# Self-attention: the denominator's move, store and broadcast DMAs go from the Activation queue to the SP queue, with new refill times for the Q/K/V buffers

A Trainium2 kernel in raw Bass, reviewed for correctness before it was run.

## The reference

~~~python
import numpy as np
import jax
import jax.numpy as jnp
def _softmax(x, axis=-1):
    return jax.nn.softmax(x, axis=axis)
def _gelu(x):
    return jax.nn.gelu(x, approximate=True)
def _silu(x):
    return jax.nn.silu(x)
def _sigmoid(x):
    return jax.nn.sigmoid(x)
def _layernorm(x, axis=-1, eps=1e-05):
    m = jnp.mean(x, axis=axis, keepdims=True)
    v = jnp.var(x, axis=axis, keepdims=True)
    return (x - m) / jnp.sqrt(v + eps)
def _scatter_add(tgt, idx, src, axis=0):
    return tgt.at[idx].add(src)
def _segment_sum(src, seg, n):
    return jax.ops.segment_sum(src, seg, n)
kernel_name = 'mk_decoder_postln_d1_seqx_r2_e2dfc6'
def setup_inputs(seed: int=0):
    np.random.seed(seed)
    _w = jnp.asarray
    def _rec_inputs():
        import jax
        import jax.numpy as jnp
        _rk = jax.random.key(seed)
        x = 7.22e-05 + 1 * jax.random.normal(jax.random.fold_in(_rk, 1), (2, 2048, 512), jnp.float32)
        _lenS = 2048 - jax.random.randint(jax.random.fold_in(_rk, 7), (2,), 0, max(1, 2048 // 4) + 1, jnp.int32)
        _lenS2 = 77 - jax.random.randint(jax.random.fold_in(_rk, 8), (2,), 0, max(1, 77 // 4) + 1, jnp.int32)
        _ctx_1024P = jax.random.normal(jax.random.fold_in(_rk, 11), (2, 16, 512), jnp.float32)
        _ctx_1024c = jax.random.dirichlet(jax.random.fold_in(_rk, 511), 0.3 * jnp.ones((16,), jnp.float32), (2, 77))
        _ctx_1024t = jnp.einsum('bsk,bkd->bsd', _ctx_1024c, _ctx_1024P)
        _ctx_1024t = _ctx_1024t * jax.lax.rsqrt(jnp.mean(jnp.square(_ctx_1024t)) + 1e-12) * 0.953939
        ctx_1024 = 4.13588e-05 + 0.999923 * (_ctx_1024t + 0.3 * jax.random.normal(jax.random.fold_in(_rk, 611), (2, 77, 512), jnp.float32))
        _validS = jnp.arange(2048)[None, :] < _lenS[:, None]
        _validS2 = jnp.arange(77)[None, :] < _lenS2[:, None]
        _causal = jnp.tril(jnp.ones((2048, 2048), dtype=bool))
        mask_Bx1x1xS2_ff0 = jnp.where(jnp.ones((2, 1, 1, 77), dtype=bool), 0.0, -1000000000.0).astype(jnp.float32)
        return (x, ctx_1024, mask_Bx1x1xS2_ff0)
    x, ctx_1024, mask_Bx1x1xS2_ff0 = _rec_inputs()
    def _L0_attn_setup():
        import jax, jax.numpy as jnp
        import numpy as np
        B, T, D, H = (2, 1024, 512, 16)
        key = jax.random.key(seed)
        k0, k1, k2, k3 = jax.random.split(key, 4)
        s = 0.02
        return {'x': jax.random.normal(k0, (B, T, D), dtype=jnp.float32), 'Wqkv': jax.random.normal(k1, (3 * D, D), dtype=jnp.float32) * s, 'Wout': jax.random.normal(k2, (D, D), dtype=jnp.float32) * s, 'bout': jax.random.normal(k3, (D,), dtype=jnp.float32) * s}
    _L0_attn_all = _L0_attn_setup()
    _L0_attn_in = {k: v for k, v in _L0_attn_all.items() if k in ('Wqkv', 'Wout', 'bout')}
    del _L0_attn_all
    def _L0_xattn_setup():
        import jax, jax.numpy as jnp
        import numpy as np
        D_MODEL = 512
        NUM_HEADS = 16
        HEAD_DIM = D_MODEL // NUM_HEADS
        NEG = -1000000000.0
        def _split_heads(x):
            B, S, _ = x.shape
            return x.reshape(B, S, NUM_HEADS, HEAD_DIM).transpose(0, 2, 1, 3)
        key = jax.random.key(seed)
        ks = jax.random.split(key, 12)
        B, S = (4, 1024)
        scale = 1.0 / np.sqrt(D_MODEL)
        return {'q': jax.random.normal(ks[0], (B, S, D_MODEL), jnp.float32), 'k': jax.random.normal(ks[1], (B, S, D_MODEL), jnp.float32), 'v': jax.random.normal(ks[2], (B, S, D_MODEL), jnp.float32), 'mask': jnp.zeros((B, 1, 1, S), jnp.float32), 'Wq': jax.random.normal(ks[3], (D_MODEL, D_MODEL), jnp.float32) * scale, 'bq': jnp.zeros((D_MODEL,), jnp.float32), 'Wk': jax.random.normal(ks[4], (D_MODEL, D_MODEL), jnp.float32) * scale, 'bk': jnp.zeros((D_MODEL,), jnp.float32), 'Wv': jax.random.normal(ks[5], (D_MODEL, D_MODEL), jnp.float32) * scale, 'bv': jnp.zeros((D_MODEL,), jnp.float32), 'Wo': jax.random.normal(ks[6], (D_MODEL, D_MODEL), jnp.float32) * scale, 'bo': jnp.zeros((D_MODEL,), jnp.float32)}
    _L0_xattn_all = _L0_xattn_setup()
    _L0_xattn_in = {k: v for k, v in _L0_xattn_all.items() if k in ('Wq', 'bq', 'Wk', 'bk', 'Wv', 'bv', 'Wo', 'bo')}
    del _L0_xattn_all
    def _L0_ffn_setup():
        import jax, jax.numpy as jnp
        import numpy as np
        D_MODEL = 512
        D_FF = 2048
        N_EXPERTS = 8
        D_EXPERT = D_FF // N_EXPERTS
        TOP_K = 2
        LB_WEIGHT = 0.01
        B, S = (4, 1024)
        def _top_k_softmax(logits, k):
            vals, _ = jax.lax.top_k(logits, k)
            thresh = vals[..., -1:]
            masked = jnp.where(logits >= thresh, logits, -jnp.inf)
            return jax.nn.softmax(masked, axis=-1)
        key = jax.random.key(seed)
        ks = jax.random.split(key, 8)
        x = jax.random.normal(ks[0], (B, S, D_MODEL), dtype=jnp.float32)
        w1 = jax.random.normal(ks[1], (N_EXPERTS, D_MODEL, D_EXPERT), dtype=jnp.float32) * (1.0 / np.sqrt(D_MODEL))
        b1 = jnp.zeros((N_EXPERTS, D_EXPERT), dtype=jnp.float32)
        w2 = jax.random.normal(ks[2], (N_EXPERTS, D_EXPERT, D_MODEL), dtype=jnp.float32) * (1.0 / np.sqrt(D_EXPERT))
        b2 = jnp.zeros((N_EXPERTS, D_MODEL), dtype=jnp.float32)
        centroids = jax.random.normal(ks[3], (N_EXPERTS, D_MODEL), dtype=jnp.float32) * 0.02
        w_route = jax.random.normal(ks[4], (N_EXPERTS, D_MODEL), dtype=jnp.float32) * (1.0 / np.sqrt(D_MODEL))
        return {'x': x, 'w1': w1, 'b1': b1, 'w2': w2, 'b2': b2, 'centroids': centroids, 'w_route': w_route}
    _L0_ffn_all = _L0_ffn_setup()
    _L0_ffn_in = {k: v for k, v in _L0_ffn_all.items() if k in ('w1', 'b1', 'w2', 'b2', 'centroids', 'w_route')}
    del _L0_ffn_all
    return {'x': x, 'ctx_1024': ctx_1024, 'mask_Bx1x1xS2_ff0': mask_Bx1x1xS2_ff0, 'L0_attn_Wqkv': _L0_attn_in['Wqkv'], 'L0_attn_Wout': _L0_attn_in['Wout'], 'L0_attn_bout': _L0_attn_in['bout'], 'L0_xattn_Wq': _L0_xattn_in['Wq'], 'L0_xattn_bq': _L0_xattn_in['bq'], 'L0_xattn_Wk': _L0_xattn_in['Wk'], 'L0_xattn_bk': _L0_xattn_in['bk'], 'L0_xattn_Wv': _L0_xattn_in['Wv'], 'L0_xattn_bv': _L0_xattn_in['bv'], 'L0_xattn_Wo': _L0_xattn_in['Wo'], 'L0_xattn_bo': _L0_xattn_in['bo'], 'L0_ffn_w1': _L0_ffn_in['w1'], 'L0_ffn_b1': _L0_ffn_in['b1'], 'L0_ffn_w2': _L0_ffn_in['w2'], 'L0_ffn_b2': _L0_ffn_in['b2'], 'L0_ffn_centroids': _L0_ffn_in['centroids'], 'L0_ffn_w_route': _L0_ffn_in['w_route']}
def reference(x, ctx_1024, mask_Bx1x1xS2_ff0, L0_attn_Wqkv, L0_attn_Wout, L0_attn_bout, L0_xattn_Wq, L0_xattn_bq, L0_xattn_Wk, L0_xattn_bk, L0_xattn_Wv, L0_xattn_bv, L0_xattn_Wo, L0_xattn_bo, L0_ffn_w1, L0_ffn_b1, L0_ffn_w2, L0_ffn_b2, L0_ffn_centroids, L0_ffn_w_route):
    import jax
    import jax.numpy as jnp
    def _L0_attn_ref(x, Wqkv, Wout, bout):
        import jax, jax.numpy as jnp
        import numpy as np
        B, T, D, H = (2, 1024, 512, 16)
        b, t, d = x.shape
        h = H
        dh = d // h
        qkv = x @ Wqkv.T
        q, k, v = jnp.split(qkv, 3, axis=-1)
        def merge_heads(z):
            return z.reshape(b, t, h, dh).transpose(0, 2, 1, 3)
        q, k, v = map(merge_heads, (q, k, v))
        scale = dh ** (-0.5)
        dots = jnp.einsum('bhid,bhjd->bhij', q, k) * scale
        causal_mask = jnp.triu(jnp.ones((t, t), dtype=bool), 1)
        dots = jnp.where(causal_mask, -jnp.inf, dots)
        attn = jax.nn.softmax(dots, axis=-1)
        out = jnp.einsum('bhij,bhjd->bhid', attn, v)
        out = out.transpose(0, 2, 1, 3).reshape(b, t, d)
        return out @ Wout.T + bout
    def _L0_xattn_ref(q, k, v, mask, Wq, bq, Wk, bk, Wv, bv, Wo, bo):
        import jax, jax.numpy as jnp
        import numpy as np
        D_MODEL = 512
        NUM_HEADS = 16
        HEAD_DIM = D_MODEL // NUM_HEADS
        NEG = -1000000000.0
        def _split_heads(x):
            B, S, _ = x.shape
            return x.reshape(B, S, NUM_HEADS, HEAD_DIM).transpose(0, 2, 1, 3)
        qh = _split_heads(q @ Wq + bq)
        kh = _split_heads(k @ Wk + bk)
        vh = _split_heads(v @ Wv + bv)
        scores = jnp.einsum('bhqd,bhkd->bhqk', qh, kh) / jnp.sqrt(jnp.asarray(HEAD_DIM, jnp.float32))
        attn = jax.nn.softmax(scores + mask * NEG, axis=-1)
        out = jnp.einsum('bhqk,bhkd->bhqd', attn, vh)
        B, H, Sq, Dh = out.shape
        out = out.transpose(0, 2, 1, 3).reshape(B, Sq, H * Dh)
        return out @ Wo + bo
    def _L0_ffn_ref(x, w1, b1, w2, b2, centroids, w_route):
        import jax, jax.numpy as jnp
        import numpy as np
        D_MODEL = 512
        D_FF = 2048
        N_EXPERTS = 8
        D_EXPERT = D_FF // N_EXPERTS
        TOP_K = 2
        LB_WEIGHT = 0.01
        B, S = (4, 1024)
        def _top_k_softmax(logits, k):
            vals, _ = jax.lax.top_k(logits, k)
            thresh = vals[..., -1:]
            masked = jnp.where(logits >= thresh, logits, -jnp.inf)
            return jax.nn.softmax(masked, axis=-1)
        eps = 1e-12
        x_norm = x / jnp.maximum(jnp.linalg.norm(x, axis=-1, keepdims=True), eps)
        c_norm = centroids / jnp.maximum(jnp.linalg.norm(centroids, axis=-1, keepdims=True), eps)
        cos_scores = jnp.einsum('bsd,ed->bse', x_norm, c_norm)
        route_scores = jnp.einsum('bsd,ed->bse', x, w_route)
        logits = cos_scores + route_scores
        gates = _top_k_softmax(logits, TOP_K)
        h = jax.nn.gelu(jnp.einsum('bsd,edh->bseh', x, w1) + b1, approximate=False)
        expert_out = jnp.einsum('bseh,ehd->bsed', h, w2) + b2
        out = jnp.einsum('bse,bsed->bsd', gates, expert_out)
        return out
    x = _layernorm(x + _L0_attn_ref(x, L0_attn_Wqkv, L0_attn_Wout, L0_attn_bout), axis=-1)
    x = _layernorm(x + _L0_xattn_ref(x, ctx_1024, ctx_1024, mask_Bx1x1xS2_ff0, L0_xattn_Wq, L0_xattn_bq, L0_xattn_Wk, L0_xattn_bk, L0_xattn_Wv, L0_xattn_bv, L0_xattn_Wo, L0_xattn_bo), axis=-1)
    x = _layernorm(x + _L0_ffn_ref(x, L0_ffn_w1, L0_ffn_b1, L0_ffn_w2, L0_ffn_b2, L0_ffn_centroids, L0_ffn_w_route), axis=-1)
    return x
_drawn_inputs = setup_inputs
def setup_inputs(seed=0):
    import zlib
    import numpy as np
    out = dict(_drawn_inputs(seed))
    spreads = {'L0_xattn_bq': (0.0, 0.1),
     'L0_xattn_bk': (0.0, 0.1),
     'L0_xattn_bv': (0.0, 0.1),
     'L0_xattn_bo': (0.0, 0.1),
     'L0_ffn_b1': (0.0, 0.1),
     'L0_ffn_b2': (0.0, 0.1)}
    factors = {}
    for name, (base, spread) in spreads.items():
        noise = np.random.default_rng([zlib.crc32(name.encode()), seed]).standard_normal(out[name].shape)
        drawn = base * np.exp(spread * noise) if base else spread * noise
        out[name] = jnp.asarray(drawn.astype(out[name].dtype))
    for name, factor in factors.items():
        out[name] = (out[name] * factor).astype(out[name].dtype)
    return out
~~~

## The kernel before

This version failed with a semaphore race:

~~~text
SemaphoreRace: Activation (I-4482) increments semaphore 157:inv_loaded from 64 to 80 and is not ordered after Pool (I-2478)'s wait for it >= 64, which can be met by Activation (I-4377) (incremented it to 64) and also by this update: on hardware the wait may pass after either.
~~~

Parts that the change does not touch are left out, as marked.

~~~python
from contextlib import ExitStack
import concourse.bass as bass
from concourse import mybir
F32, F16, BF16 = mybir.dt.float32, mybir.dt.float16, mybir.dt.bfloat16
ALU, ACT, AX = mybir.AluOpType, mybir.ActivationFunctionType, mybir.AxisListType
B, T, D, H, DH = 2, 2048, 512, 16, 32
S2 = 77
E, DE = 8, 256
N = B * T
P = 128
KT = D // P
HG = P // DH
NG = H // HG
CH = 512
NC = N // CH
CPB = T // CH
TT = CH // P
FT = E * DE // P
EPS = 1e-5
NEG = -1e9
XS = 32.0
WS = 512.0
UN = 1.0 / (XS * WS)
QK = XS * XS
MASKED = -1e30
TERMS = ((0, 0), (1, 0), (0, 1))
class Count:
    def __init__(self, nc, stack, name, per):
        self.sem, self.per = stack.enter_context(nc.semaphore(name)), per
# ... lines 30 to 33 left out
def sems(nc, stack, name, n):
    return [stack.enter_context(nc.semaphore(f"{name}{s}")) for s in range(n)]
# ... lines 36 to 41 left out
def project(nc, S, xT, wqkvT, ctxT, wk, wv, woutT, wq, wo, w1, w2, centroids, routeT, smalls, bk, bv,
            q_parts, k_parts, v_rows, w_parts, k_blocks, v_ctx):
    OT = 2 * KT
    PER = OT + TT
    NB, NQ, NV, NU = 8, 4, 2, 2
    RAWS = 2
    KVC = B * S2
# ... lines 49 to 55 left out
    NP = len(pieces)
    KEEP = sum(dst is not None for _, dst, _ in pieces)
    SLOTS = [(u, o) for u in range(NC - 1) for o in (2, 6)]
    PIECE_AT = {SLOTS[n]: n for n in range(NP)}
    CTX, CENT = 4, 5
    ITEMS = []
# ... lines 62 to 67 left out
    NUMBER = {item: n for n, item in enumerate(ITEMS)}
# ... lines 69 to 71 left out
    with ExitStack() as stack:
        sb = lambda *a: stack.enter_context(nc.sbuf_tensor(*a))
        sem = lambda name: stack.enter_context(nc.semaphore(name))
# ... lines 75 to 91 left out
        prod = stack.enter_context(nc.psum_tensor("prod", [P, NB, CH], F32))
# ... lines 93 to 107 left out
        def piece_parts(n):
            dst = pieces[n][1]
            return dst if dst is not None else [cut[:, n % RAWS, s] for s in range(2)]
        @block.sync
        def _(sp):
# ... lines 113 to 123 left out
            def store_piece(n):
                if pieces[n][2] is not None:
                    sp.wait_ge(piece_lo, n + 1)
                    sp.dma_start(w_parts[pieces[n][2]], cut[:, n % RAWS]).then_inc(cut_stored[n % RAWS], 16)
# ... lines 128 to 140 left out
            for u in range(NC):
                for o in range(OT):
# ... lines 143 to 148 left out
                    n = PIECE_AT.get((u, o - 1))
                    if n is not None:
                        store_piece(n)
                        if n + RAWS < NP:
# ... lines 153 to 177 left out
            for a in range(RAWS):
                sp.wait_ge(cut_stored[a], 16 * sum(p[2] is not None and n % RAWS == a for n, p in enumerate(pieces)))
            sp.wait_ge(kv_stored, 32)
            sp.wait_ge(small_loaded, 16 * len(smalls))
# ... lines 182 to 192 left out
        def _(act):
# ... lines 194 to 202 left out
            def split_piece(n):
                act.wait_ge(raw_loaded[n % RAWS], 16 * (n // RAWS + 1))
                done = sum(p[2] is not None and k % RAWS == n % RAWS for k, p in enumerate(pieces[:n]))
                if pieces[n][2] is not None and done:
                    act.wait_ge(cut_stored[n % RAWS], 16 * done)
                nc.scalar.activation(piece_parts(n)[0], raw[:, n % RAWS], ACT.Copy, scale=WS).then_inc(piece_hi, 1)
# ... lines 209 to 212 left out
            for u in range(NC):
# ... lines 214 to 227 left out
                if u == CTX:
                    act.wait_ge(cleared, 1)
                    act.wait_ge(ctx_loaded, 48)
                    for g in range(NG):
                        n = NUMBER["key", u, g]
                        act.wait_ge(prod_ready, n + 1)
                        for h in range(HG):
                            rows = slice(h * DH, (h + 1) * DH)
                            last = nc.scalar.activation(
                                blocks[rows, :, g, h * S2:(h + 1) * S2],
# ... lines 238 to 328 left out
                        for t in range(KT):
                            last = nc.tensor.matmul(bank[:, 0:KVC], raw_k[:, t * D + g * P:t * D + (g + 1) * P],
                                                    ctx[:, t], start=(t == 0), stop=(t == KT - 1))
                        last.then_inc(prod_ready, 1)
                    for b in range(B):
                        bank = product(NUMBER["val", u, b])
                        for t in range(KT):
                            last = nc.tensor.matmul(bank[0:S2], ctx[:, t, b * S2:(b + 1) * S2],
                                                    raw_v[:, t * D:(t + 1) * D], start=(t == 0), stop=(t == KT - 1))
                        last.then_inc(prod_ready, 1)
                if u == CENT:
                    pe.wait_ge(consts, 3)
                    pe.wait_ge(cent_ready, 1)
                    bank = product(NUMBER["cent", u, 0])
                    for t in range(KT):
                        last = nc.tensor.transpose(bank[:, t * E:(t + 1) * E], cent[:, t * P:(t + 1) * P],
                                                   S["ident"][0:E, 0:E])
                    last.then_inc(prod_ready, 1)
def self_attention(nc, S, x_rows, q_parts, k_parts, v_rows, o_parts, inv_rows):
    NR = 3 * DH
    NM = NR + 2
    GROUPS = B * NG
    LAPS = GROUPS // 2
    KU = [(c, kt) for c in range(CPB) for kt in range((c + 1) * TT)]
    VU = [(c, kt, h) for c, kt in KU for h in range(HG)]
    AUX = []
    LATER = 4
    for c in range(CPB):
        items = [("max", c, (j, h, s)) for j in range(TT) for h in range(HG) for s in range(c + 1)]
        AUX += items[:LATER] + [("rows", c - 1, None)] * (c > 0) + items[LATER:]
    AUX.append(("rows", CPB - 1, None))
    LAST_MAX = [max(n for n, x in enumerate(AUX) if x[:2] == ("max", c)) for c in range(CPB)]
    NKU, NVU, NAUX = len(KU), len(VU), len(AUX)
    POOLED = [[n for n, (k, kt) in enumerate(KU) if k == c and (kt >= c * TT or kt % 3 != 2)]
              for c in range(CPB)]
    ADDS = [n for tiles in POOLED for n in tiles[1:]]
    NP = 5
    RING = 3
    VALUES, SUMS = 4, 6
    TOTALS = 8
    TAKEN = VALUES + 1, TOTALS + 1
    DEN_MOVED = TAKEN[1] + 1
    INVERTED = DEN_MOVED + 8
    INV_STORED = INVERTED + 2
    INV_LOADED = INV_STORED + 6
    SCALED = INV_LOADED + 8
    UPPER = SCALED + 8
    LOWER = UPPER + 3
    STORED = LOWER + 2
    TAIL = STORED + 1
    REFILLED = [TAIL + 20 * c for c in range(CPB)]
    READY = 6
    SCALE = DH ** -0.5 / QK
    LAST_TILE = [max(n for n, k in enumerate(KU) if k[0] == c) for c in range(CPB)]
    CHUNK_OF = {t: c for c, t in enumerate(LAST_TILE)}
    def schedule():
        off = lambda c, kt: max(kt - c * TT, 0) * P
        steps = [0.06 + 0.6 * (CH - off(c, kt)) / CH for c, kt, _ in VU]
        busy = [0.0] * NVU
        for t in LAST_TILE:
            busy[(t * HG + HG - 1 + INVERTED) % NVU] += 0.2
        cost = []
        for what, c, unit in AUX:
            if what == "rows":
                cost.append(1.0 if c < CPB - 1 else 2.0)
            else:
                j, _, s = unit
                cost.append(0.06 + 0.53 * (1.0 if s < c else (j + 1) / TT))
        rate = (sum(cost) + sum(busy)) / sum(steps)
        ends = [sum(cost[:n + 1]) for n in range(NAUX)]
        spent = [sum(rate * a - b for a, b in zip(steps[:u], busy[:u])) for u in range(NVU + 1)]
        def done(u, lead):
            t = spent[u % NVU] + lead + (u // NVU) * ends[-1]
            laps, rest = divmod(t, ends[-1])
            return int(laps) * NAUX + sum(e <= rest + 1e-9 for e in ends)
        lead = 0.0
        starts = [min(n for n, v in enumerate(VU) if v[0] == c) for c in range(CPB)]
        turns = [n for n, x in enumerate(AUX) if x[0] == "rows"]
        while any(done(starts[c] - READY, lead) <= turns[c] for c in range(CPB)):
            lead += 0.2
        most = 0
        out = []
        for u in range(NVU + 1):
            most = max(most, done(u, lead))
            out.append(most)
        out[NVU] = out[0] + NAUX
        return out
    DONE = schedule()
    def done_by(p):
        return DONE[p % NVU] + p // NVU * NAUX
    def before(n, ring, per):
        k = n % per
        return n - ring if k >= ring else n - k - 1 - (per - 1 - k) % ring
    def adds_upto(k):
        return k // NKU * len(ADDS) + sum(
            max(sum(n <= k % NKU for n in tiles[1:]), tiles[0] <= k % NKU) for tiles in POOLED if tiles)
    def laps(engine, step):
        for s in range(TAIL):
            step(0, s, 0, None)
        with engine.Fori(0, LAPS - 1) as i:
            for s in range(TAIL, TAIL + 2 * NVU):
                step(i, s, None, None)
        for s in range(TAIL, TAIL + 2 * NVU):
            step(LAPS - 1, s, None, 2 * NVU)
    def unit_at(s, lag, first, end):
        p = s - lag
        return None if (first is not None and p < first) or (end is not None and p >= end) else p
    def tile_at(s, lag, first, end):
        p = unit_at(s, lag, first, end)
        return p // HG if p is not None and p % HG == HG - 1 else None
    def chunk_at(s, lag, first, end):
        k = tile_at(s, lag, first, end)
        return k // NKU * CPB + CHUNK_OF[k % NKU] if k is not None and k % NKU in CHUNK_OF else None
    AHEAD = AUX.index(("rows", 0, None)) + 10
    def aux_at(s, first, end):
        if first is not None:
            reached = [AHEAD + (done_by(TAIL) - AHEAD) * n // TAIL for n in (s, s + 1)]
        else:
            reached = done_by(s), done_by(s + 1)
        return [n for n in range(*reached) if end is None or n < 2 * NAUX]
    with ExitStack() as stack:
        sb = lambda *a: stack.enter_context(nc.sbuf_tensor(*a))
        ps = lambda *a: stack.enter_context(nc.psum_tensor(*a))
# ... lines 452 to 455 left out
        total = sb("total", [P, 2, HG, CH], F32)
        ones = sb("ones", [P, DH], F32)
        ident_f = sb("ident_f", [P, P], F32)
        ident = sb("ident_bf", [P, P], BF16)
# ... lines 460 to 464 left out
        o_raw = sb("o_raw", [P, 2, CH], F32)
        den = sb("den", [P, 2, CH], F32)
        inv_small = sb("inv_small", [P, 2, CH // DH], F32)
        inv = sb("inv", [P, 2, CH], F32)
        o_sb = sb("o_sb", [P, CH], F32)
        o_out = sb("o_out", [P, 2, 2, CH], F16)
# ... lines 471 to 474 left out
        made, const_ready, factors_ready = (stack.enter_context(nc.semaphore(s)) for s in
# ... lines 476 to 480 left out
        den_moved, inv_stored, inv_loaded = (stack.enter_context(nc.semaphore(s)) for s in
                                             ("den_moved", "inv_stored", "inv_loaded"))
        st_ready = Count(nc, stack, "st_ready", 2 * NVU)
        exp_done = Count(nc, stack, "exp_done", 2 * NVU)
        pv_done = Count(nc, stack, "pv_done", 2 * NKU)
        den_ready = Count(nc, stack, "den_ready", 2 * CPB)
        o_taken = Count(nc, stack, "o_taken", 2 * CPB)
        den_taken = Count(nc, stack, "den_taken", 2 * CPB)
        added = Count(nc, stack, "added", 2 * len(ADDS))
        s_ready = Count(nc, stack, "s_ready", 2 * NAUX)
        s_read = Count(nc, stack, "s_read", 2 * NAUX)
        max_ready = Count(nc, stack, "max_ready", 2 * CPB)
        upper_ready = Count(nc, stack, "upper_ready", 2 * CPB)
        recips = Count(nc, stack, "recips", 2 * CPB)
        scaled = Count(nc, stack, "scaled", 2 * CPB)
        o_hi_done = Count(nc, stack, "o_hi_done", 2 * CPB)
# ... lines 497 to 499 left out
        def _(pool):
# ... lines 501 to 512 left out
            pool.wait_ge(const_ready, 2)
            nc.gpsimd.memset(k_pair[0][NR:NM], QK).then_inc(factors_ready, 1)
            pool.wait_ge(factors_ready, 1)
            nc.gpsimd.memset(k_pair[1][NR:NM], QK).then_inc(factors_ready, 1)
            pool.wait_ge(factors_ready, 2)
            added.lead(pool)
            scaled.lead(pool)
            split_done.lead(pool)
            def step(i, s, first, end):
                k = tile_at(s, 1, first, end)
                if k is not None and k % NKU in ADDS:
                    c, n = KU[k % NKU][0], adds_upto(k) - 1
                    starts = k % NKU == POOLED[c][1]
                    pool.wait_ge(exp_done.sem, exp_done.at(i, HG * k + HG - 1))
                    off = max(KU[k % NKU][1] - c * TT, 0) * P
                    summed = total[:, c % 2]
                    if starts:
                        pool.wait_ge(den_ready.sem, den_ready.at(i, k // NKU * CPB + c - 2))
                        other = probs[:, (k // NKU * NKU + POOLED[c][0]) % NP]
                    else:
                        pool.wait_ge(added.sem, added.at(i, n - 1))
                        other = summed
                    last = nc.gpsimd.tensor_tensor(summed[:, :, off:], other[:, :, off:], probs[:, k % NP, :, off:],
                                                   ALU.add)
                    if starts and off:
                        last = nc.gpsimd.tensor_copy(summed[:, :, 0:off], other[:, :, 0:off])
                    last.then_inc(added.sem, 1)
                c = chunk_at(s, SCALED, first, end)
                if c is not None:
                    pool.wait_ge(inv_loaded, 16 * (2 * CPB * i + c + 1))
                    pool.wait_ge(split_done.sem, split_done.at(i, c - 1))
                    nc.gpsimd.tensor_tensor(o_sb[:], o_raw[:, c % 2], inv[:, c % 2],
                                            ALU.mult).then_inc(scaled.sem, 1)
                c = chunk_at(s, LOWER, first, end)
                if c is not None:
                    pool.wait_ge(o_hi_done.sem, o_hi_done.at(i, c))
                    nc.gpsimd.tensor_tensor(o_out[:, c % 2, 1], o_sb[:], o_out[:, c % 2, 0],
                                            ALU.subtract).then_inc(split_done.sem, 1)
            laps(pool, step)
        @block.sync
        def _(sp):
            def load(g, a, c):
                b, f = g // NG, (g % NG) * P
                cols = bass.ds(b * T + c * CH, CH)
                for rows, parts, order in ((k_pair[a][:, :, c * CH:(c + 1) * CH], k_parts, (0, 0, 1)),
                                           (q_pair[a][:, c], q_parts, (0, 1, 0))):
                    for r, part in enumerate(order):
                        sp.dma_start(rows[r * DH:(r + 1) * DH],
                                     parts[part, bass.ds(f, P), cols].rearrange("(h p) n -> p h n", p=DH)).then_inc(
                                         qk_loaded[a][c], 16)
                if c == 0:
                    sp.dma_start(v_sb[a][:], v_rows[bass.ds(b * T, T), bass.ds(f, P)].rearrange(
                        "(t p) f -> p t f", p=P)).then_inc(v_loaded[a], 16)
            def turn(i, n):
                c = n // NAUX * CPB + AUX[n % NAUX][1]
                sp.wait_ge(s_read.sem, s_read.at(i, n))
                for part in range(2):
                    sp.dma_start(q_pair[c // CPB % 2][NR + part:NR + part + 1, c % CPB].rearrange("a h n -> a (h n)"),
                                 max_rows[:, c % 2, part]).then_inc(rows_moved[c % 2], 16)
            def step(i, s, first, end):
                for n in aux_at(s, first, end):
                    if AUX[n % NAUX][0] == "rows":
                        turn(i, n)
                if end is not None and s == TAIL:
                    for a in range(2):
                        sp.wait_ge(o_stored[a], stored_at(CPB * (LAPS - 1)))
                    load_rows(sp, S, x_rows, o_parts, 0)
                for c in range(CPB):
                    k = tile_at(s, REFILLED[c], first, end)
                    if k is not None and k % NKU == NKU - 1 and (end is None or k < 0):
                        sp.wait_ge(pv_done.sem, pv_done.at(i, k))
                        load(2 * i + k // NKU + 2, k // NKU % 2, c)
                c = chunk_at(s, STORED, first, end)
                if c is not None:
                    sp.wait_ge(split_done.sem, split_done.at(i, c))
                    g = 2 * i + c // CPB
                    b, f = g // NG, (g % NG) * P
                    sp.dma_start(o_parts[:, bass.ds(f, P), bass.ds(b * T + c % CPB * CH, CH)].rearrange(
                        "s p n -> p s n"), o_out[:, c % 2]).then_inc(o_stored[c % 2], 16)
            start_stored(sp, o_stored, rows_moved)
            for c in range(CPB):
                load(0, 0, c)
            for n in range(AHEAD):
                if AUX[n][0] == "rows":
                    turn(0, n)
            for c in range(CPB):
                if REFILLED[c] <= TAIL:
                    load(1, 1, c)
            laps(sp, step)
            for a in range(2):
                sp.wait_ge(o_stored[a], stored_at(CPB * LAPS))
                sp.wait_ge(rows_moved[a], stored_at(2 * CPB * LAPS))
        @block.scalar
        def _(act):
            exp_done.lead(act)
            o_taken.lead(act)
            den_taken.lead(act)
            o_hi_done.lead(act)
            upper_ready.lead(act)
            def upper(i, n):
                k = n // NAUX * CPB + AUX[n % NAUX][1]
                slot = n % (2 * NAUX) % RING
                act.wait_ge(s_ready.sem, s_ready.at(i, n))
                act.wait_ge(rows_moved[k % 2], stored_at(2 * (CPB * i + k // 2)))
                nc.scalar.activation(max_rows[:, k % 2, 0], s_ps[0:HG * TT, slot, 0:P], ACT.Copy,
                                     scale=-1.0 / QK).then_inc(upper_ready.sem, 1)
            def step(i, s, first, end):
                for n in aux_at(s, first, end):
                    if AUX[n % NAUX][0] == "rows":
                        upper(i, n)
                p = unit_at(s, 0, first, end)
                if p is not None:
                    c, kt, h = VU[p % NVU]
                    off = max(kt - c * TT, 0) * P
                    k = p // HG
                    act.wait_ge(st_ready.sem, st_ready.at(i, p))
                    if h == 0:
                        act.wait_ge(pv_done.sem, pv_done.at(i, k - NP))
                        act.wait_ge(added.sem, added.at(i, adds_upto(k - NP) - 1))
                    nc.scalar.activation(probs[:, k % NP, h, off:], st_ps[:, p % (2 * NVU) % RING, off:], ACT.Exp,
                                         scale=SCALE).then_inc(exp_done.sem, 1)
                c = chunk_at(s, TAKEN[0], first, end)
                if c is not None:
                    act.wait_ge(pv_done.sem, pv_done.at(i, c // CPB * NKU + LAST_TILE[c % CPB]))
                    act.wait_ge(scaled.sem, scaled.at(i, c - 2))
                    nc.scalar.activation(o_raw[:, c % 2], o_ps[:], ACT.Copy).then_inc(o_taken.sem, 1)
                c = chunk_at(s, TAKEN[1], first, end)
                if c is not None:
                    act.wait_ge(den_ready.sem, den_ready.at(i, c))
                    nc.scalar.activation(den[:, c % 2], den_ps[:], ACT.Copy, scale=1.0 / XS).then_inc(den_taken.sem, 1)
                c = chunk_at(s, DEN_MOVED, first, end)
                if c is not None:
                    act.wait_ge(den_taken.sem, den_taken.at(i, c))
                    act.dma_start(inv_small[:, c % 2], den[0:P:DH, c % 2]).then_inc(den_moved, 16)
                c = chunk_at(s, INV_STORED, first, end)
                if c is not None:
                    act.wait_ge(recips.sem, recips.at(i, c))
                    act.dma_start(inv_rows[c % 2].rearrange("h (a b) -> (h a) b", b=CH // DH),
                                 inv_small[:, c % 2]).then_inc(inv_stored, 16)
                c = chunk_at(s, INV_LOADED, first, end)
                if c is not None:
                    act.wait_ge(inv_stored, 16 * (2 * CPB * i + c + 1))
                    act.dma_start(inv[:, c % 2], inv_rows[c % 2].rearrange("h (a n) -> h a n", a=1).broadcast_to(
                        [HG, DH, CH])).then_inc(inv_loaded, 16)
                c = chunk_at(s, UPPER, first, end)
                if c is not None:
                    act.wait_ge(scaled.sem, scaled.at(i, c))
                    act.wait_ge(o_stored[c % 2], stored_at(CPB * i + c // 2))
                    nc.scalar.activation(o_out[:, c % 2, 0], o_sb[:], ACT.Copy).then_inc(o_hi_done.sem, 1)
            for n in range(AHEAD):
                if AUX[n][0] == "rows":
                    upper(0, n)
            laps(act, step)
        @block.vector
        def _(dve):
            for count in (s_read, max_ready, recips):
                count.lead(dve)
            def aux(i, n):
                what, c, unit = AUX[n % NAUX]
                slot = n % (2 * NAUX) % RING
                k = n // NAUX * CPB + c
                dve.wait_ge(s_ready.sem, s_ready.at(i, n))
                if what == "rows":
                    dve.wait_ge(upper_ready.sem, upper_ready.at(i, k))
                    nc.vector.scalar_tensor_tensor(max_rows[:, k % 2, 1], s_ps[0:HG * TT, slot, 0:P], -1.0 / QK,
                                                   max_rows[:, k % 2, 0], ALU.mult,
                                                   ALU.subtract).then_inc(s_read.sem, 1)
                    return
                j, h, s = unit
                width = CH if s < c else (j + 1) * P
                nc.vector.reduce_max(seg_max[:, k % 2, h, j, s:s + 1], s_ps[:, slot, 0:width], AX.X).then_inc(s_read.sem, 1)
                if n % NAUX == LAST_MAX[c]:
                    dve.wait_ge(s_read.sem, s_read.at(i, n))
                    nc.vector.reduce_max(row_max[:], seg_max[:, k % 2, :, :, 0:c + 1], AX.X).then_inc(max_ready.sem, 1)
            def step(i, s, first, end):
                for n in aux_at(s, first, end):
                    aux(i, n)
                c = chunk_at(s, INVERTED, first, end)
                if c is not None:
                    dve.wait_ge(den_moved, 16 * (2 * CPB * i + c + 1))
                    nc.vector.reciprocal(inv_small[:, c % 2], inv_small[:, c % 2]).then_inc(recips.sem, 1)
            for n in range(AHEAD):
                aux(0, n)
            laps(dve, step)
        @block.tensor
        def _(pe):
            for count in (st_ready, pv_done, den_ready, s_ready):
                count.lead(pe)
            def aux(i, n):
                what, c, unit = AUX[n % NAUX]
                k = n // NAUX * CPB + c
                slot, a = n % (2 * NAUX) % RING, k // CPB % 2
                pe.wait_ge(s_read.sem, s_read.at(i, before(n, RING, 2 * NAUX)))
                if what == "rows":
# ... lines 707 to 721 left out
            def scores(i, p):
# ... lines 723 to 734 left out
                last.then_inc(st_ready.sem, 1)
            heads = [slice(h * DH, (h + 1) * DH) for h in range(HG)]
            def values(i, k):
                c, kt = KU[k % NKU]
# ... lines 739 to 750 left out
            def sums(i, k):
# ... lines 752 to 755 left out
                if opens:
                    pe.wait_ge(den_taken.sem, den_taken.at(i, k // NKU * CPB + c - 1))
                for h, out in enumerate(heads):
                    last = nc.tensor.matmul(den_ps[out, :], ones[:], probs[:, k % NP, h], start=opens, stop=False)
                last.then_inc(pv_done.sem, 1)
            def totals(i, c):
                opens = all(n in POOLED[c % CPB] for n, (x, _) in enumerate(KU) if x == c % CPB)
                if opens:
                    pe.wait_ge(den_taken.sem, den_taken.at(i, c - 1))
                pe.wait_ge(added.sem, added.at(i, adds_upto(c // CPB * NKU + LAST_TILE[c % CPB]) - 1))
                for h, out in enumerate(heads):
                    last = nc.tensor.matmul(den_ps[out, :], ones[:], total[:, c % 2, h], start=opens, stop=True)
                last.then_inc(den_ready.sem, 1)
            def step(i, s, first, end):
                p = unit_at(s, 0, first, end)
                if p is not None:
                    scores(i, p)
                todo = aux_at(s, first, end)
                for n in todo[:1]:
                    aux(i, n)
                k = tile_at(s, VALUES, first, end)
                if k is not None:
                    values(i, k)
                k = tile_at(s, SUMS, first, end)
                if k is not None:
                    sums(i, k)
                c = chunk_at(s, TOTALS, first, end)
                if c is not None:
                    totals(i, c)
                for n in todo[1:]:
# ... lines 786 to 795 left out
def chains(nc, W, S, weights, x_rows, o_parts, mask, k_blocks, v_ctx, out):
    KS = HG * S2
    SCALE = DH ** -0.5
    USES = (["dve"] * TT + ["dve"] * TT + ["act"] * KT + ["dve"] * (TT * NG)
# ... lines 800 to 802 left out
    AT_S = AT_Q + KT
    AT_PV = AT_S + TT * NG
    AT_O = AT_PV + (HG + 1) * NG
    AT_TURN = [AT_PV + max(g * (HG + 1) - 1, 0) for g in range(NG)]
    AT_VAL = [AT_TURN[g + 1] + HG for g in range(NG - 1)] + [AT_O - 1]
    AT_T2 = AT_O + TT
    AT_R = AT_T2 + TT
    AT_G = AT_R + 1
    NUSE, CB, FB = len(USES), 4, 4
    UNITS = []
# ... lines 813 to 815 left out
    NUNIT = len(UNITS)
    F_USES = ["act" if kind == "hidden" else "dve" for kind, _, _ in UNITS]
    assert 2 * NUSE % CB == 0 and 2 * NUNIT % FB == 0
    PLAN = [("out", 1), ("norm1", 2), ("turn1", 3), ("query", 1), ("scores0", 3), ("scores1", 7), ("scores2", 7),
            ("scores3", 6), ("probs0", 0), ("probs1", 1), ("pv0", 1), ("probs2", 0), ("pv1", 1), ("probs3", 0),
            ("pv2", 3), ("pv3", 1), ("out2", 6), ("norm2", 3), ("turn2", 2), ("route", 4), ("gate", 0)]
    STAGES, FILL = zip(*PLAN)
    assert sum(FILL) == NUNIT
    FROM = [sum(FILL[:n]) for n in range(len(FILL))]
    LOOPED = (NC - 2) // 2
# ... lines 826 to 833 left out
    with ExitStack() as stack:
        sb = lambda *a: stack.enter_context(nc.sbuf_tensor(*a))
# ... lines 836 to 846 left out
        cps = stack.enter_context(nc.psum_tensor("cps", [P, CB, CH], F32))
        fps = stack.enter_context(nc.psum_tensor("fps", [P, FB, CH], F32))
        def count(name, per):
            return Count(nc, stack, name, 2 * per)
        def sem(name):
            return stack.enter_context(nc.semaphore(name))
# ... lines 853 to 938 left out
        def _(pool):
            lead(pool, (biased, rooted, probs_ready, norm_rooted), (rooted3,))
            def add_row(row, c):
                nc.gpsimd.tensor_tensor(x1[:], x1[:], row[:].rearrange("p (a n) -> p a n", a=1).broadcast_to(
                    [P, TT, D]), ALU.add).then_inc(c.sem, 1)
            def root(var, c, width):
                nc.gpsimd.tensor_tensor(var, var, power[:, 0:width], ALU.pow).then_inc(c.sem, 1)
            def chain(i, u, stage):
# ... lines 947 to 954 left out
                elif stage.startswith("scores"):
                    at_end = int(stage[-1])
                    for j in ([at_end - 1] if at_end else []) + ([at_end] if at_end == TT - 1 else []):
                        pool.wait_ge(inverted.sem, at(inverted, i, u, j))
                        nc.gpsimd.tensor_tensor(soft[:, j], soft[:, j], ssum[:, j, :].rearrange(
                            "p (h a) -> p h a", a=1).broadcast_to([P, H, S2]), ALU.mult).then_inc(probs_ready.sem, 1)
                elif stage == "out2":
                    pool.wait_ge(varied.sem, at(varied, i, u, 1))
# ... lines 963 to 1023 left out
        def _(dve):
# ... lines 1025 to 1058 left out
            def softmax_start(i, u, j):
                for g in range(NG):
                    bank = wait_product(i, u, AT_S + j * NG + g)
                    nc.vector.scalar_tensor_tensor(
                        soft[:, j, g * HG:(g + 1) * HG], bank[:, 0:KS].rearrange("p (h s) -> p h s", h=HG), SCALE,
                        mask_sb[:].rearrange("p (a s) -> p a s", a=1).broadcast_to([P, HG, S2]), ALU.mult,
                        ALU.add).then_inc(dve_read.sem, 1)
                dve.wait_ge(dve_read.sem, at(dve_read, i, u, nth(USES, AT_S + j * NG + NG - 1)))
                nc.vector.reduce_max(smax[:, j], soft[:, j], AX.X).then_inc(smaxed.sem, 1)
                dve.wait_ge(smaxed.sem, at(smaxed, i, u, j))
                nc.vector.tensor_tensor(soft[:, j], soft[:, j], smax[:, j].rearrange("p (h a) -> p h a", a=1)
                                        .broadcast_to([P, H, S2]), ALU.subtract).then_inc(shifted.sem, 1)
            def softmax_end(i, u, j):
                dve.wait_ge(exped.sem, at(exped, i, u, j))
# ... lines 1073 to 1075 left out
            def chain(i, u, stage):
# ... lines 1077 to 1118 left out
                elif stage == "route":
# ... lines 1120 to 1122 left out
                    bank = wait_product(i, u, AT_R)[:, 0:TT * 2 * E].rearrange("p (j n) -> p j n", j=TT)
                    wide = lambda a: a.rearrange("p (j a) -> p j a", a=1).broadcast_to([P, TT, E])
                    nc.vector.scalar_tensor_tensor(weight[:], bank[:, :, 0:E], UN, wide(rnorm[:]), ALU.mult,
                                                   ALU.mult).then_inc(routed.sem, 1)
# ... lines 1127 to 1133 left out
                    for r, step in ((0, 4), (half, 7)):
# ... lines 1135 to 1138 left out
                        nc.vector.tensor_tensor(chosen[:, r:r + half], logit[:, r:r + half],
                                                top[:, r:r + half, 1:2].broadcast_to([P, half, E]),
                                                ALU.is_ge).then_inc(routed.sem, 1)
                    dve.wait_ge(routed.sem, at(routed, i, u, 7))
                    nc.vector.tensor_tensor(logit[:], logit[:], top[:, :, 0:1].broadcast_to([P, TT, E]),
                                            ALU.subtract).then_inc(routed.sem, 1)
                elif stage == "gate":
# ... lines 1146 to 1151 left out
                    dve.wait_ge(routed.sem, at(routed, i, u, 11))
                    wide = gsum[:].rearrange("p (j a) -> p j a", a=1).broadcast_to([P, TT, E])
                    nc.vector.tensor_tensor(gates[:], weight[:], wide, ALU.mult).then_inc(routed.sem, 1)
                    nc.vector.scalar_tensor_tensor(gates_un[p][:], weight[:], UN, wide, ALU.mult,
# ... lines 1156 to 1185 left out
        def _(pe):
# ... lines 1187 to 1208 left out
            def chain(i, u, stage):
# ... lines 1210 to 1253 left out
                elif stage.startswith("pv"):
# ... lines 1255 to 1257 left out
                    for h in range(HG):
                        f = (g * HG + h) * DH
                        last = nc.tensor.matmul(bank[h * DH:(h + 1) * DH], vals[:, f:f + DH], turned(g)[:, h],
                                                start=True, stop=True)
                    last.then_inc(c_ready.sem, 1)
# ... lines 1263 to 1291 left out
def layer(nc, x_rows, xT, ctxT, mask, wqkvT, woutT, bout, wq, bq, wk, bk, wv, bv, wo, bo, w1, b1, w2, b2, centroids,
          routeT, out):
    dram = lambda name, shape, dt: nc.dram_tensor(name, shape, dt).ap()
    q_parts, k_parts, o_parts = (dram(n, [2, D, N], F16) for n in ("q_parts", "k_parts", "o_parts"))
    v_rows = dram("v_rows", [N, D], F32)
    inv_rows = dram("inv_rows", [2, HG, CH], F32)
    w_parts = dram("w_parts", [2 * KT, P, 2, KT * D], F16)
    k_blocks, v_ctx = dram("k_blocks", [B, P, NG * HG * S2], F32), dram("v_ctx", [B, S2, D], F32)
    with ExitStack() as stack:
        S = lasting(nc, stack)
        smalls = [(S["bout_bc"][:], bout.partition_broadcast(P)), (S["bo_bc"][:], bo.partition_broadcast(P)),
                  (S["bq_sb"][:], bq), (S["b1_sb"][:], b1), (S["b2_sb"][:], b2)]
        project(nc, S, xT, wqkvT, ctxT, wk, wv, woutT, wq, wo, w1, w2, centroids, routeT, smalls, bk, bv,
                q_parts, k_parts, v_rows, w_parts, k_blocks, v_ctx)
        self_attention(nc, S, x_rows, q_parts, k_parts, v_rows, o_parts, inv_rows)
        second_half(nc, S, x_rows, o_parts, mask, w_parts, k_blocks, v_ctx, out)
def lasting(nc, stack):
    S = {}
    for name, shape, dt in (("x1", [P, TT, D], F32), ("oT", [P, 2, KT, CH], F16), ("ident", [P, P], F32),
                            ("power", [P, H], F32), ("bout_bc", [P, D], F32), ("bo_bc", [P, D], F32),
                            ("bq_sb", [P, KT], F32), ("b1_sb", [P, FT], F32), ("b2_sb", [E, D], F32)):
        S[name] = stack.enter_context(nc.sbuf_tensor("keep_" + name, shape, dt))
    for name, shape in (("wout_p", [P, KT, D]), ("wq_p", [P, KT, D]), ("wo_p", [P, KT, D]),
                        ("route_p", [P, KT, 2 * E])):
        S[name] = [stack.enter_context(nc.sbuf_tensor(f"{name}_{s}", shape, F16)) for s in ("hi", "lo")]
    for name in ("x_loaded", "oT_loaded"):
        S[name] = stack.enter_context(nc.semaphore("half_" + name))
    return S
def second_half(nc, S, x_rows, o_parts, mask, w_parts, k_blocks, v_ctx, out):
    with ExitStack() as stack:
        W = dict(S)
        def resident(name, shape, dt):
            W[name] = stack.enter_context(nc.sbuf_tensor(name, shape, dt))
        for name, shape in (("w1_p", [P, KT, E * DE]), ("w2_p", [P, FT, D])):
            W[name] = [stack.enter_context(nc.sbuf_tensor(f"{name}_{s}", shape, F16)) for s in ("hi", "lo")]
        resident("work", [P, 2, TT * D], F32)
        for name, shape, dt in (("x2", [P, TT, D], F32), ("x2T", [P, 2, KT, CH], F16)):
            W[name] = [stack.enter_context(nc.sbuf_tensor(f"{name}_{a}", shape, dt)) for a in range(2)]
# ... lines 1330 to 1337 left out
_INPUTS = ["x", "ctx_1024", "mask_Bx1x1xS2_ff0", "L0_attn_Wqkv", "L0_attn_Wout", "L0_attn_bout", "L0_xattn_Wq",
           "L0_xattn_bq", "L0_xattn_Wk", "L0_xattn_bk", "L0_xattn_Wv", "L0_xattn_bv", "L0_xattn_Wo", "L0_xattn_bo",
           "L0_ffn_w1", "L0_ffn_b1", "L0_ffn_w2", "L0_ffn_b2", "L0_ffn_centroids", "L0_ffn_w_route"]
def kernel(**inputs):
# ... lines 1342 to 1356 left out
    handles = {k: nc.dram_tensor(f"{k}_in", v.shape, F32, kind="ExternalInput").ap() for k, v in arrays.items()}
    out = nc.dram_tensor("out", [N, D], F32, kind="ExternalOutput").ap()
# ... lines 1359 to 1362 left out
~~~

## The change

The reciprocal of the softmax denominator takes three small DMAs per chunk: `den` into `inv_small`, `inv_small` to `inv_rows` in DRAM, and a broadcast back into `inv`. The change issues all three from SP, at the same step lags, so that Activation no longer stops its stream of exponentials to wait for `recips` and `inv_stored`. The next group's Q/K loads move to lags 50, 83, 90 and 97, so that they fall between the denominator DMAs. The V load goes with the last chunk, because V is needed later than Q and K.

~~~diff
--- before.py
+++ after.py
@@ -375,9 +375,9 @@
     UPPER = SCALED + 8
     LOWER = UPPER + 3
     STORED = LOWER + 2
     TAIL = STORED + 1
-    REFILLED = [TAIL + 20 * c for c in range(CPB)]
+    REFILLED = [50, 83, 90, 97]
     READY = 6
     SCALE = DH ** -0.5 / QK
     LAST_TILE = [max(n for n, k in enumerate(KU) if k[0] == c) for c in range(CPB)]
     CHUNK_OF = {t: c for c, t in enumerate(LAST_TILE)}
@@ -559,9 +559,9 @@
                     for r, part in enumerate(order):
                         sp.dma_start(rows[r * DH:(r + 1) * DH],
                                      parts[part, bass.ds(f, P), cols].rearrange("(h p) n -> p h n", p=DH)).then_inc(
                                          qk_loaded[a][c], 16)
-                if c == 0:
+                if c == CPB - 1:
                     sp.dma_start(v_sb[a][:], v_rows[bass.ds(b * T, T), bass.ds(f, P)].rearrange(
                         "(t p) f -> p t f", p=P)).then_inc(v_loaded[a], 16)
             def turn(i, n):
                 c = n // NAUX * CPB + AUX[n % NAUX][1]
@@ -581,8 +581,22 @@
                     k = tile_at(s, REFILLED[c], first, end)
                     if k is not None and k % NKU == NKU - 1 and (end is None or k < 0):
                         sp.wait_ge(pv_done.sem, pv_done.at(i, k))
                         load(2 * i + k // NKU + 2, k // NKU % 2, c)
+                c = chunk_at(s, DEN_MOVED, first, end)
+                if c is not None:
+                    sp.wait_ge(den_taken.sem, den_taken.at(i, c))
+                    sp.dma_start(inv_small[:, c % 2], den[0:P:DH, c % 2]).then_inc(den_moved, 16)
+                c = chunk_at(s, INV_STORED, first, end)
+                if c is not None:
+                    sp.wait_ge(recips.sem, recips.at(i, c))
+                    sp.dma_start(inv_rows[c % 2].rearrange("h (a b) -> (h a) b", b=CH // DH),
+                                 inv_small[:, c % 2]).then_inc(inv_stored, 16)
+                c = chunk_at(s, INV_LOADED, first, end)
+                if c is not None:
+                    sp.wait_ge(inv_stored, 16 * (2 * CPB * i + c + 1))
+                    sp.dma_start(inv[:, c % 2], inv_rows[c % 2].rearrange("h (a n) -> h a n", a=1).broadcast_to(
+                        [HG, DH, CH])).then_inc(inv_loaded, 16)
                 c = chunk_at(s, STORED, first, end)
                 if c is not None:
                     sp.wait_ge(split_done.sem, split_done.at(i, c))
                     g = 2 * i + c // CPB
@@ -639,22 +653,8 @@
                 c = chunk_at(s, TAKEN[1], first, end)
                 if c is not None:
                     act.wait_ge(den_ready.sem, den_ready.at(i, c))
                     nc.scalar.activation(den[:, c % 2], den_ps[:], ACT.Copy, scale=1.0 / XS).then_inc(den_taken.sem, 1)
-                c = chunk_at(s, DEN_MOVED, first, end)
-                if c is not None:
-                    act.wait_ge(den_taken.sem, den_taken.at(i, c))
-                    act.dma_start(inv_small[:, c % 2], den[0:P:DH, c % 2]).then_inc(den_moved, 16)
-                c = chunk_at(s, INV_STORED, first, end)
-                if c is not None:
-                    act.wait_ge(recips.sem, recips.at(i, c))
-                    act.dma_start(inv_rows[c % 2].rearrange("h (a b) -> (h a) b", b=CH // DH),
-                                 inv_small[:, c % 2]).then_inc(inv_stored, 16)
-                c = chunk_at(s, INV_LOADED, first, end)
-                if c is not None:
-                    act.wait_ge(inv_stored, 16 * (2 * CPB * i + c + 1))
-                    act.dma_start(inv[:, c % 2], inv_rows[c % 2].rearrange("h (a n) -> h a n", a=1).broadcast_to(
-                        [HG, DH, CH])).then_inc(inv_loaded, 16)
                 c = chunk_at(s, UPPER, first, end)
                 if c is not None:
                     act.wait_ge(scaled.sem, scaled.at(i, c))
                     act.wait_ge(o_stored[c % 2], stored_at(CPB * i + c // 2))
~~~

## The check

The check is the build for the chip, then a run in the instruction-level simulator with its race detector on. The run must end, and the outputs must be finite and agree with the reference within bounds. The ways it can end:

A. it passes
B. a data race: two accesses to the same memory (SBUF, PSUM or DRAM) that nothing orders, a PSUM bank conflict among them
C. a semaphore race: a wait that different increments can meet, or an increment or clear that is not ordered with a wait and can change what the wait sees
D. deadlock or hang: instructions wait on each other for ever, whether the build finds the cycle, the simulator stops, or the run times out
E. NaN or inf turns up in an output or on the way
F. wrong values: finite, but they differ from the reference by more than the check allows
G. a read of memory that was never written or still holds another tile's data, or an access out of bounds
H. the build refuses the kernel: no space, an operand or instruction that the hardware rules do not allow, or a check of the builder such as low-precision accumulation
I. the chip stops the program with an error

## The review, before the run

**Step numbers.** A tile has 4 units, and chunks 0 to 3 have 4, 8, 12 and 16 tiles. Their last units are therefore 15, 47, 95 and 159, and chunk 4 (chunk 0 of the next group) ends at 175. The lags are `TAKEN` 5 and 9, `DEN_MOVED` 10, `INVERTED` 18, `INV_STORED` 20, `INV_LOADED` 26, `SCALED` 34, `UPPER` 42, `LOWER` 45, `STORED` 47 and `TAIL` 48. The tightest gap is 16 steps, from chunk 3 to chunk 4.

**`inv_loaded` (least trusted).** Pool waits `16 * (2 * CPB * i + c + 1)`, which is 64 for chunk 3, at step 193. The next increment, 64 to 80, comes from chunk 4's broadcast at step 175 + 26 = 201. The question is whether anything orders it after Pool's wait.
- In the old code Activation reached that DMA at 201. Its own `scaled` wait for chunk 3 (`UPPER`, 159 + 42 = 201) stood later in the same step, which is exactly the reported race.
- On SP the first wait that proves Pool passed is `split_done` for chunk 3 in `STORED`, at 159 + 47 = 206. That is five steps after the DMA.
- Other paths need something Pool signals after step 193. `scaled(3)` is read by Activation at 201 (`UPPER`) and at 212 (chunk 5's `TAKEN[0]`). The next add, tile 48 at step 196, is first needed by the exponential of tile 53, at step 212.
- SP's DMA at 201 depends on `inv_stored(4)`, `recips(4)` (DVE step 193), `den_moved(4)` and `den_taken(4)` (Activation step 184). Chunk 4's `TAKEN[0]` proves only `scaled(2)`. `turn` waits on `s_read`, which involves PE, DVE and Activation at steps no later than SP's own.

So nothing orders this increment after Pool's wait. The other transitions in the first pair of groups are safe: `STORED` falls at 62, 94 and 142, before broadcasts at 73, 121 and 185. The Trainium skill's DMA page ("DMA: Bandwidth & Descriptors") describes the hazard: with two DMAs in flight on one semaphore, the later one's increments can satisfy the earlier one's wait.

**Other semaphores of the moved chain.**
- `den_moved`: SP waits `recips(3)` at 179, before issuing chunk 4's move at 185. Safe.
- `inv_stored`: SP both waits and issues, at 185 and then 195. Safe.
- `recips`: DVE's chunk 4 needs `den_moved(4)`, which follows SP's wait for `recips(3)`. Safe.
- `den_taken` now has SP as a reader. SP's wait at 169 leads through `den_moved(3)`, DVE step 177 and later `s_read` to PE. PE's aux waits three items back, and it runs about one item per step before `totals(4)` at 183. `den_ready(4)` then reaches Activation at 184. Ordered, with a small margin.

**Buffers.**
- `den`, `inv` and `inv_rows` are overwritten two chunks later, after `scaled(c-2)` in `TAKEN[0]`. That follows the move, the store and the broadcast. Safe.
- `inv_small` is refilled only after SP has waited for the earlier `inv_stored`. Safe.

**Refills.** `REFILLED` now exceeds `TAIL` everywhere, so no load takes the `<= TAIL` preload, and group 1 loads at steps 49, 82, 89 and 96. Its first maxima come near step 90 with chunk 0 and need chunk 1 near step 100. V is needed after step 160. `load` still follows `pv_done.at(i, k)`, so no reader is overtaken. Each group still gets one V load, and `k < 0` still covers group 7 in the last lap.

**Deadlock.** Every new SP wait names work from an earlier step (`den_taken` lag 9 before 10, `recips` 18 before 20, `inv_stored` 20 before 26). No cycle was found.

**Shapes and numerics.** The three DMA patterns are copied verbatim, and no arithmetic changes.

Chances: A 5%, B 3%, C 87%, D 2%, E 0.5%, F 1%, G 0.5%, H 0.5%, I 0.5%.

Forecast: C

## The result

The version failed with a semaphore race.

~~~text
SemaphoreRace: SP (I-3185) increments semaphore 157:inv_loaded from 64 to 80 and is not ordered after Pool (I-2478)'s wait for it >= 64, which can be met by SP (I-3172) (incremented it to 64) and also by this update: on hardware the wait may pass after either.
~~~

## The repair

A later version passed the same check. Against the failing version:

~~~diff
--- before.py
+++ after.py
@@ -472,20 +472,19 @@
         s_ps = ps("s_ps", [P, RING, CH], F32)
         o_ps = ps("o_ps", [P, CH], F32)
         den_ps = ps("den_ps", [P, CH], F32)
         made, const_ready, factors_ready = (stack.enter_context(nc.semaphore(s)) for s in
                                             ("made", "const_ready", "factors_ready"))
         qk_loaded = [sems(nc, stack, f"qk_loaded{a}_", CPB) for a in range(2)]
         v_loaded = sems(nc, stack, "v_loaded", 2)
         o_stored = sems(nc, stack, "o_stored", 2)
         rows_moved = sems(nc, stack, "rows_moved", 2)
-        den_moved, inv_stored, inv_loaded = (stack.enter_context(nc.semaphore(s)) for s in
-                                             ("den_moved", "inv_stored", "inv_loaded"))
+        den_moved, inv_stored, inv_loaded = (sems(nc, stack, s, 2) for s in ("den_moved", "inv_stored", "inv_loaded"))
         st_ready = Count(nc, stack, "st_ready", 2 * NVU)
         exp_done = Count(nc, stack, "exp_done", 2 * NVU)
         pv_done = Count(nc, stack, "pv_done", 2 * NKU)
         den_ready = Count(nc, stack, "den_ready", 2 * CPB)
         o_taken = Count(nc, stack, "o_taken", 2 * CPB)
         den_taken = Count(nc, stack, "den_taken", 2 * CPB)
         added = Count(nc, stack, "added", 2 * len(ADDS))
         s_ready = Count(nc, stack, "s_ready", 2 * NAUX)
         s_read = Count(nc, stack, "s_read", 2 * NAUX)
@@ -533,19 +532,19 @@
                         pool.wait_ge(added.sem, added.at(i, n - 1))
                         other = summed
                     last = nc.gpsimd.tensor_tensor(summed[:, :, off:], other[:, :, off:], probs[:, k % NP, :, off:],
                                                    ALU.add)
                     if starts and off:
                         last = nc.gpsimd.tensor_copy(summed[:, :, 0:off], other[:, :, 0:off])
                     last.then_inc(added.sem, 1)
                 c = chunk_at(s, SCALED, first, end)
                 if c is not None:
-                    pool.wait_ge(inv_loaded, 16 * (2 * CPB * i + c + 1))
+                    pool.wait_ge(inv_loaded[c % 2], 16 * (CPB * i + c // 2 + 1))
                     pool.wait_ge(split_done.sem, split_done.at(i, c - 1))
                     nc.gpsimd.tensor_tensor(o_sb[:], o_raw[:, c % 2], inv[:, c % 2],
                                             ALU.mult).then_inc(scaled.sem, 1)
                 c = chunk_at(s, LOWER, first, end)
                 if c is not None:
                     pool.wait_ge(o_hi_done.sem, o_hi_done.at(i, c))
                     nc.gpsimd.tensor_tensor(o_out[:, c % 2, 1], o_sb[:], o_out[:, c % 2, 0],
                                             ALU.subtract).then_inc(split_done.sem, 1)
             laps(pool, step)
@@ -579,29 +578,29 @@
                     load_rows(sp, S, x_rows, o_parts, 0)
                 for c in range(CPB):
                     k = tile_at(s, REFILLED[c], first, end)
                     if k is not None and k % NKU == NKU - 1 and (end is None or k < 0):
                         sp.wait_ge(pv_done.sem, pv_done.at(i, k))
                         load(2 * i + k // NKU + 2, k // NKU % 2, c)
                 c = chunk_at(s, DEN_MOVED, first, end)
                 if c is not None:
                     sp.wait_ge(den_taken.sem, den_taken.at(i, c))
-                    sp.dma_start(inv_small[:, c % 2], den[0:P:DH, c % 2]).then_inc(den_moved, 16)
+                    sp.dma_start(inv_small[:, c % 2], den[0:P:DH, c % 2]).then_inc(den_moved[c % 2], 16)
                 c = chunk_at(s, INV_STORED, first, end)
                 if c is not None:
                     sp.wait_ge(recips.sem, recips.at(i, c))
                     sp.dma_start(inv_rows[c % 2].rearrange("h (a b) -> (h a) b", b=CH // DH),
-                                 inv_small[:, c % 2]).then_inc(inv_stored, 16)
+                                 inv_small[:, c % 2]).then_inc(inv_stored[c % 2], 16)
                 c = chunk_at(s, INV_LOADED, first, end)
                 if c is not None:
-                    sp.wait_ge(inv_stored, 16 * (2 * CPB * i + c + 1))
+                    sp.wait_ge(inv_stored[c % 2], 16 * (CPB * i + c // 2 + 1))
                     sp.dma_start(inv[:, c % 2], inv_rows[c % 2].rearrange("h (a n) -> h a n", a=1).broadcast_to(
-                        [HG, DH, CH])).then_inc(inv_loaded, 16)
+                        [HG, DH, CH])).then_inc(inv_loaded[c % 2], 16)
                 c = chunk_at(s, STORED, first, end)
                 if c is not None:
                     sp.wait_ge(split_done.sem, split_done.at(i, c))
                     g = 2 * i + c // CPB
                     b, f = g // NG, (g % NG) * P
                     sp.dma_start(o_parts[:, bass.ds(f, P), bass.ds(b * T + c % CPB * CH, CH)].rearrange(
                         "s p n -> p s n"), o_out[:, c % 2]).then_inc(o_stored[c % 2], 16)
             start_stored(sp, o_stored, rows_moved)
             for c in range(CPB):
@@ -683,19 +682,19 @@
                 nc.vector.reduce_max(seg_max[:, k % 2, h, j, s:s + 1], s_ps[:, slot, 0:width], AX.X).then_inc(s_read.sem, 1)
                 if n % NAUX == LAST_MAX[c]:
                     dve.wait_ge(s_read.sem, s_read.at(i, n))
                     nc.vector.reduce_max(row_max[:], seg_max[:, k % 2, :, :, 0:c + 1], AX.X).then_inc(max_ready.sem, 1)
             def step(i, s, first, end):
                 for n in aux_at(s, first, end):
                     aux(i, n)
                 c = chunk_at(s, INVERTED, first, end)
                 if c is not None:
-                    dve.wait_ge(den_moved, 16 * (2 * CPB * i + c + 1))
+                    dve.wait_ge(den_moved[c % 2], 16 * (CPB * i + c // 2 + 1))
                     nc.vector.reciprocal(inv_small[:, c % 2], inv_small[:, c % 2]).then_inc(recips.sem, 1)
             for n in range(AHEAD):
                 aux(0, n)
             laps(dve, step)
         @block.tensor
         def _(pe):
             for count in (st_ready, pv_done, den_ready, s_ready):
                 count.lead(pe)
             def aux(i, n):
~~~

## Why

**The lines.** One semaphore, `inv_loaded`, counts the broadcast of every chunk. Pool waits `pool.wait_ge(inv_loaded, 16 * (2 * CPB * i + c + 1))` at lag `SCALED`, which is 34. SP issues the DMA that ends in `.then_inc(inv_loaded, 16)` at lag `INV_LOADED`, which is 26.

**The count.** Chunks 0 to 3 have 4, 8, 12 and 16 tiles of 4 units, so their last units are 15, 47, 95 and 159. Chunk 4 is the first chunk of the next group and ends at unit 175. With `i` = 0, Pool's wait for 64 is chunk 3's. The increment to 64 is chunk 3's broadcast (I-3172), and the one from 64 to 80 is chunk 4's (I-3185).

**The order.**
- SP issues chunk 3's broadcast at step 159 + 26 = 185.
- Pool waits for 64 at step 159 + 34 = 193.
- SP issues chunk 4's broadcast at step 175 + 26 = 201.
- SP's first wait that proves Pool got past 193 is `split_done` for chunk 3, in `STORED`, at 159 + 47 = 206.

SP's waits for chunk 4 up to that DMA (`den_taken`, `recips` and `inv_stored`) do not depend on Pool's wait for chunk 3. Activation's `TAKEN[0]` for chunk 4 proves only `scaled` of chunk 2. SP does not wait on `inv_loaded` for chunk 3's increment to 64 either, so the increment to 80 can also meet the wait for 64, as the message says.

With `split_done` as the proof, one shared semaphore needs consecutive chunks more than 47 − 26 = 21 units apart. Within a group the gaps are 32, 48 and 64. Between groups the gap is 16.

The earlier version had the same fault on Activation, against the same Pool wait. Its broadcast of chunk 4 stood before the `scaled` wait for chunk 3 in step 201. Moving the DMA to SP changed the incrementing engine and added no order between that increment and Pool's wait.

**The repair.** Three places remove the fault: `inv_loaded` becomes two semaphores, SP increments `inv_loaded[c % 2]`, and Pool waits `16 * (CPB * i + c // 2 + 1)` on that one. Chunk 3 now waits for 32 on `inv_loaded[1]`. The next increment there is chunk 5's, at 207 + 26 = 233, after SP's `split_done` wait at 206. Chunks two apart are at least 48 units apart, so the margin of 21 holds at every turn of the group. No other increment can meet the wait any more, so this is a cure and not a silencing of the check.

The same split of `den_moved` and `inv_stored` is not needed for this message. SP waits for `recips` of chunk 3 at 179, before chunk 4's move at 185. SP itself waits for `inv_stored` of chunk 3 at 185, before its next store at 195. A repair that splits `inv_loaded` alone is not run.

The refill times and the V load stay as they were in the version that passed, so they have no part in the fault.

## On a chip

For this pair harm is unlikely. The Trainium skill's page "DMA: Bandwidth & Descriptors" says that with two DMAs in flight on one semaphore, the later one's early increments can fill the count before the earlier one's data has landed. By the code, chunk 4's broadcast first waits for its own reciprocal and store, so the overlap may be rare; no run on a chip is shown.

## The review in hindsight

The review named the fault and its letter. The deciding step was to ask which wait of SP first proves that Pool has passed its own: "On SP the first wait that proves Pool passed is `split_done` for chunk 3 in `STORED`, at 159 + 47 = 206. That is five steps after the DMA."

It also closed the indirect paths by step number (`scaled`, the next add, `recips`, `den_taken`), so the conclusion did not rest on the direct path alone. It found that `den_moved` and `inv_stored` were ordered, which fits a message that names only `inv_loaded`. Its finding that the refills were safe agrees with the passing version, which keeps them. No real flaw shows.

## What to carry to other kernels

When a DMA moves to another queue to cure a semaphore race, find the first wait on the new queue that proves the old waiter has passed, and check that it comes before the next increment. In a software pipeline with uneven units, test the shortest gap, which here lies between the last chunk of one group and the first of the next. One semaphore per in-flight slot, indexed like the buffer, can let the waits that protect the buffer order the increments too; check that the issuing engine is ordered after every waiter on the slot before it uses the slot again.
